# A change to a kernel

A Trainium2 kernel in raw Bass. Each change is traced through the code before it is run; then its result is given, and at the end why.

## The inputs

From the reference program:

~~~python
kernel_name = 'mk_adj_resnorm_d2_adj_r2_282e44'
~~~

The reference program's inputs, by name, type and shape:

~~~text
x: float32 [8, 1024, 128]
adj: float32 [1024, 1024]
L0_gnn_W1: float32 [128, 256]
L0_gnn_W2: float32 [256, 512]
L0_gnn_W3: float32 [512, 128]
L1_gnn_Wg0: float32 [128, 128]
L1_gnn_bg0: float32 [128]
L1_gnn_Wg1: float32 [128, 128]
L1_gnn_bg1: float32 [128]
L1_gnn_Wih: float32 [4, 512, 128]
L1_gnn_Whh: float32 [4, 512, 128]
L1_gnn_bih: float32 [4, 512]
L1_gnn_bhh: float32 [4, 512]
~~~

## The kernel

This version passes the check below. Parts that the changes do not touch are left out, as marked.

~~~python
from collections import namedtuple
from contextlib import ExitStack
import numpy as np
import concourse.bass as bass
import concourse.mybir as mybir
F32 = mybir.dt.float32
F32R = mybir.dt.float32r
I32 = mybir.dt.int32
ALU = mybir.AluOpType
ACT = mybir.ActivationFunctionType
P = 128
BANK = 512
# ... lines 13 to 24 left out
def build(nc, x, adj_t, w1, w2, w3, wg0, bg0, wg1, bg1, wih_t, whh_t, bih, bhh, xn, out):
    B, N, F = x.shape[0], P * x.shape[2], x.shape[3]
    H1, H2 = w1.shape[1], w2.shape[1]
    MT = N // P
# ... lines 29 to 35 left out
    with ctx:
# ... lines 37 to 64 left out
        s3 = sb("s3", [P, 2, MT, 2, F], F32R, r2_at)
# ... lines 66 to 74 left out
        S3_AT = {"B22": node_at, "T3": node_at + 4 * KB, "B11": r2_at, "T1": r2_at + 4 * KB, "T2": r2_at + 8 * KB,
                 "B21": r2_at + 12 * KB, "T4": big_at + 28 * KB}
# ... lines 77 to 145 left out
        x_diff = sem("x_diff")
# ... lines 147 to 158 left out
        a_mm, a_hi, a_lo = sem("a_mm"), sem("a_hi"), sem("a_lo")
# ... lines 160 to 168 left out
        gate_act = sem("gate_act")
        cell_done = sem("cell_done")
        tanh_done = sem("tanh_done")
        h_done = sem("h_done")
        runs_set = sem("runs_set")
        fin_mm = sem("fin_mm")
        fin_add = sem("fin_add")
        shift_set = sem("shift_set")
        out_ready = sem("out_ready")
        open_set = sem("open_set")
        out_early, out_done = sem("out_early"), sem("out_done")
# ... lines 180 to 186 stand in the diff
        X_FIRST, HALVED = 2, 4
        def prepared(name):
            return PRE.index(name) + 1
        def h2_names(e, half, g0, g1):
            return [f"{e} h2 {half} {g}" for g in range(g0, g1)]
        ORDER = (1, 5, 6, 3, 7, 2, 4)
        def seven(e):
            return [f"{e} P{v}" for v in ORDER]
        def w1_names(e, u0, u1):
            return [f"{e} w1 {u}" for u in range(u0, u1)]
        MM_MIDDLE = (h2_names(0, 0, 0, K3) + h2_names(0, 1, 0, 2) + ["0 s3 0"] + h2_names(0, 1, 2, K3)
                     + w1_names(1, 0, 2) + ["0 s3 1"] + w1_names(1, 2, 4))
        MM_H2 = h2_names(1, 0, 0, K3) + h2_names(1, 1, 0, 2) + ["1 s3 0"] + h2_names(1, 1, 2, K3)
        MM_TAIL = (MM_MIDDLE + seven(1)[:3] + ["flip 0 0", "flip 0 1"] + seven(1)[3:] + MM_H2
                   + ["flip 1 0", "1 s3 1", "s P1", "flip 1 1"] + seven("s")[1:] + ["back C12", "back C22", "back C11"])
        MM_TAIL_LAST = (MM_MIDDLE + seven(1) + MM_H2
                        + ["turn 0 0", "turn 1 0", "1 s3 1", "turn 0 1", "turn 1 1", "a3 first"]
                        + [f"a3 {u}" for u in range(A3)])
        PLAIN = ["0 C11", "0 C12", "0 C21", "0 C22"]
        MM_FIRST = ["x0 0", "x0 1", "x1 0", "x1 1"] + w1_names(0, 0, 4) + PLAIN + MM_TAIL
        MM_START = (["x P1", "back C21", "x P5", "x P6", "x P3", "x P7", "x P2"] + w1_names(0, 0, 2) + ["x P4"]
                    + w1_names(0, 2, 4) + seven(0))
        MM_NEXT, MM_LAST = MM_START + MM_TAIL, MM_START + MM_TAIL_LAST
        def c_names(e, *names):
            return [f"{e} {name}" for name in names]
        def hi_second(e, *names):
            return c_names(e, *names) + h2_names(e, 0, 0, K3) + h2_names(e, 1, 0, K3)
        C_ORDER = ("C12", "C22", "C11", "C21")
        X_H1 = ["x C12", "x C22", "0 h1 0", "0 h1 1", "x C11", "x C21", "0 h1 2", "0 h1 3", "w2 w3", "S1"] + PLAIN
        HI_H1 = ["1 raw 0", "1 raw 1", "1 B11", "1 T1", "1 raw 2", "1 raw 3", "1 T2", "1 B22", "1 p1", "1 T4",
                 "1 T3", "1 B21"]
# ... lines 218 to 224 stand in the diff
                    "x C21", "0 T2", "0 B22", "0 p1", "0 T4", "0 T3", "0 B21"]
        HI_NEXT = HI_START + hi_second(0, *C_ORDER) + HI_TAIL
        HI_LAST = (HI_START + hi_second(0, *C_ORDER) + HI_H1 + hi_second(1, *C_ORDER)
                   + ["s3 0 0", "s3 1 0", "s3 0 1", "s3 1 1", "n x"] + FROM_A11)
        LO_C = ("C12 sum", "C12", "C22 sum", "C22", "C11", "C21 sum", "C21")
        def lo_second(e, *names):
            return (c_names(e, *names)
# ... lines 232 to 241 stand in the diff
                    + h2_names(0, 1, 2, K3) + LO_TAIL)
        SUMS = ["sum a11 2", "sum a11 3", "sum 0", "sum 1", "sum 2", "sum 3"]
        BACK = ("C12", "C22", "C11", "C21")
        LO_START = [f"sum {name}" for name in BACK] + ["x q", "x r", "x C12 sum", "x C12", "x C22 sum", "x C22", "x C11", "0 T1 sum", "0 B11",
                           "x C21 sum", "0 T2 sum", "0 T1", "0 T4 sum", "0 T2", "0 T3 sum", "0 B22", "x C21", "0 q",
                           "0 T3", "0 B21", "0 T4", "0 r"]
        LO_NEXT = LO_START + lo_second(0, *LO_C) + LO_TAIL
        LO_LAST = (LO_START + lo_second(0, *LO_C) + LO_ONE + ["s3 0 0", "s3 1 0", "1 s3t 1", "s3 0 1", "s3 1 1", "n x"])
        TABLES = {"mm": (MM_FIRST, MM_NEXT, MM_LAST), "hi": (HI_FIRST, HI_NEXT, HI_LAST),
                  "lo": (LO_FIRST, LO_NEXT, LO_LAST)}
        def table(kind, it):
# ... lines 253 to 259 left out
        def reached(kind, it, name):
            names = table(kind, it)
            assert names.count(name) == 1, name
            return begun_at(kind, it) + (names.index(name) + 1)
        def reached_before(kind, it, name):
            names = TABLES[kind][1]
            return begun_at(kind, it) + (names.index(name) + 1 - len(names))
        def total_of(kind):
            return begun_at(kind, PAIRS - 1) + len(TABLES[kind][2])
        OF_X = {"B11": (1, 0), "B12": (0, 0), "B21": (1, 1), "B22": (0, 1)}
        def x_block(name):
            e, v = OF_X[name]
            return xp[:, e, v * QUARTER:(v + 1) * QUARTER, :].rearrange("p t c -> p (t c)")
# ... lines 273 to 284 left out
        BANK_OF = {"x0 0": 0, "x0 1": 1, "x1 0": 2, "x1 1": 3,
                   "x a": 0, "x e": 1, "x b": 2, "x c": 3, "0 w1 0": 4, "0 w1 1": 5, "0 w1 2": 6, "0 w1 3": 7,
                   "0 a": 0, "0 e": 1, "0 b": 2, "0 c": 3, "0 h2 0 0": 4, "0 h2 0 1": 5, "0 h2 0 2": 6, "0 h2 0 3": 7,
                   "0 h2 1 0": 0, "0 h2 1 1": 1, "0 s3 0": 3, "0 h2 1 2": 4, "0 h2 1 3": 5, "1 w1 0": 6, "1 w1 1": 7,
                   "0 s3 1": 2, "1 w1 2": 0, "1 w1 3": 1,
                   "1 a": 3, "1 e": 4, "1 b": 5, "1 c": 6, "1 h2 0 0": 7, "1 h2 0 1": 0, "1 h2 0 2": 1, "1 h2 0 3": 2,
                   "1 h2 1 0": 3, "1 h2 1 1": 4, "1 s3 0": 6, "1 h2 1 2": 7, "1 h2 1 3": 5,
                   "flip 0 0": 0, "flip 0 1": 1, "flip 1 0": 0, "flip 1 1": 1, "s a": 4, "s e": 5, "s b": 6, "s c": 7,
                   "back C12": 7, "back C22": 5, "back C11": 4, "back C21": 6,
                   "turn 0 0": 0, "turn 1 0": 1, "1 s3 1": 2, "turn 0 1": 3, "turn 1 1": 0,
# ... lines 295 to 297 left out
        def c_block(e, name, part):
            n = {"C11": (0, 0), "C12": (1, 0), "C21": (0, 1), "C22": (1, 1)}[name]
            if e == "s":
                return a3_out[:, ("C21", "C22", "C12", "C11").index(name), :]
            cols = slice(n[1] * BANK, (n[1] + 1) * BANK)
            if e == "x":
                if part == "raw":
                    return (node_raw, y1_raw)[n[0]][:, cols]
                return (node, y1)[n[0]][:, part, cols]
            return y2_raw[:, n[0], cols] if part == "raw" else y2[:, part, n[0], cols]
        BLOCK = {"B11": B11, "T1": T1, "T2": T2, "B22": B22, "T3": T3, "B21": B21, "T4": T4}
        def seven_block(e, name, part):
            if e == "s":
                return s7_raw[name][:] if part == "raw" else s7[name][:, part, :]
            return t7_raw[:, BLOCK[name], LO, :] if part == "raw" else t7[:, BLOCK[name], part, :]
        PLAIN_AT = {"C11": "a", "C12": "b", "C21": "e", "C22": "c"}
        def h1_part(of, part, u, t=None):
            one, other = ((B11, T3), (B21, B22))[u // 2]
# ... lines 316 to 328 left out
        def unit_at(slot, name, i):
            return units_of(slot).index((name, i))
# ... lines 331 to 389 left out
        def rows_ready(slot, t0, t1, back):
            e = slot - back
            if e == B - 1:
                return out_part[LAST_PARTS.index((t0, t1))]
            return rows_done[e - BY_PARTS] if e >= BY_PARTS else out_ready
        def parts_of(e):
            return sum(not isinstance(item, Step) and item[0] in ("scale", "shift") and slot - item[3] == e
# ... lines 397 to 401 left out
        def items(slot):
# ... lines 403 to 406 left out
            for i, item in enumerate(full):
# ... lines 408 to 425 left out
        def count(slot, name):
            return sum(item[0] == name for item in items(slot) if not isinstance(item, Step))
# ... lines 428 to 439 left out
        PER_SLOT = {
            "mm": lambda n: B_MM * (n < B),
            "lo": lambda n: (B_MM + splits(n)) * (n < B),
            "bias": lambda n: 2 * (n < B),
            "gate": lambda n: sum(len(gates_of(u.s)) for u in steps_of(n)),
            "unit": lambda n: len(steps_of(n)),
            "cell": lambda n: sum(cell_steps(u) for u in steps_of(n)),
# ... lines 447 to 449 left out
        AHEAD = {k: [sum(f(m) for m in range(n)) for n in range(SLOTS + 1)] for k, f in PER_SLOT.items()}
# ... lines 451 to 468 left out
        def before(slot, k, same):
            back, at = 0, k
            while True:
                own_steps = steps_of(slot - back)
                for i in range(at - 1, -1, -1):
                    if same(own_steps[i], back):
                        return sum(len(steps_of(slot - b)) for b in range(1, back + 1)) + k - i
# ... lines 476 to 541 left out
        def _(sp):
            def load_x(j):
                sp.dma_start(xp[:, j], x[j]).then_inc(x_in[j], 16)
            for m in range(MT):
                sp.dma_start(square_tile(m), adj_t[m * P:(m + 1) * P, :].rearrange("p (c n) -> p c n", c=2)
# ... lines 547 to 550 left out
                if m == 4:
                    sp.dma_start(w0_raw[:, 0:H1], w1).then_inc(w1_in, 16)
            sp.dma_start(w0_raw[:, H1:H1 + K2 * H2].rearrange("p (k g) -> p k g", k=K2),
                         w2.rearrange("(k p) g -> p k g", p=P)).then_inc(w0_in, 16)
            sp.dma_start(w0_raw[:, H1 + K2 * H2:].rearrange("p (k g) -> p k g", k=K3),
                         w3.rearrange("(k p) g -> p k g", p=P)).then_inc(w0_in, 16)
            for k, small in enumerate((wg0, wg1, bg0, bg1)):
                sp.dma_start(wg_raw[:, k, :], small).then_inc(lw_in, 16)
            sp.dma_start(lb_raw[:, 0, :], bih).then_inc(lw_in, 16)
            sp.dma_start(lb_raw[:, 1, :], bhh).then_inc(lw_in, 16)
            def load_pair(of):
                src = x[2 * of:2 * of + 2] if isinstance(of, int) else x[bass.ds(of * 2, 2)]
                sp.dma_start(xp[:], src.rearrange("b p t c -> p b t c")).then_inc(xp_in, 16)
            def store_pair(of):
                dst = xn[2 * of:2 * of + 2] if isinstance(of, int) else xn[bass.ds(of * 2, 2)]
# ... lines 566 to 579 stand in the diff
            sp.wait_ge(xn_out, 16 * (PAIRS - 1))
            load_pair(PAIRS - 1)
            sp.wait_ge(a_mm, reached("mm", PAIRS - 1, "1 P4"))
            for b in range(B - 2):
                sp.dma_start(xb[:, b], xn[b]).then_inc(xb_in, 16)
            sp.dma_start(lw_raw[:, 0:SKIPS, :], wih_t.rearrange("s f g -> f s g")).then_inc(lw_in, 16)
            sp.dma_start(lw_raw[:, SKIPS:, :], whh_t[1:].rearrange("s f g -> f s g")).then_inc(lw_in, 16)
            sp.wait_ge(a_mm, reached("mm", PAIRS - 1, "1 s3 1"))
            for m in range(MT):
                sp.dma_start(adj_raw[:, m, :], adj_t[m * P:(m + 1) * P, :]).then_inc(adj_in[m], 16)
            with sp.Fori(0, OUT_BEFORE_LATE) as b:
                sp.wait_ge(out_ready, b + 2)
                sp.dma_start(out[bass.ds(b, 1)].rearrange("b p t c -> p (b t) c"),
                             xb[:, bass.ds(b, 1)].rearrange("p b t c -> p (b t) c")).then_inc(out_early, 16)
            for b in range(OUT_BEFORE_LATE, B - 1):
                if b < BY_PARTS:
                    sp.wait_ge(out_ready, b + 2)
                else:
                    sp.wait_ge(rows_done[b - BY_PARTS], parts_of(b))
                sp.dma_start(out[b], xb[:, b]).then_inc(out_done, 16)
            for v, (t0, t1) in enumerate(LAST_PARTS):
                sp.wait_ge(out_part[v], 1)
                sp.dma_start(out[B - 1][:, t0:t1, :],
                             xb[:, B - 1, t0:t1, :]).then_inc(out_done, 16)
            sp.wait_ge(out_early, 16 * OUT_BEFORE_LATE)
            sp.wait_ge(out_done, 16 * (B - 1 + len(LAST_PARTS) - OUT_BEFORE_LATE))
        @block.gpsimd
        def _(pool):
            nc.gpsimd.memset(ident_f[:], 1.0).then_inc(eye_set, 1)
            pool.wait_ge(eye_set, 1)
            nc.gpsimd.affine_select(out=ident_f[:], in_=ident_f[:], compare_op=ALU.is_equal, fill=0.0,
                                    base=0, pattern=[[-1, P]], channel_multiplier=1).then_inc(eye_set, 1)
            def x_diffs(it):
# ... lines 613 to 625 stand in the diff
            back = 1
            for slot in range(back, SLOTS):
                steps = steps_of(slot)
                ready = max(k for k, u in enumerate(steps) if u.p == 1 and u.back == back)
                if slot - back < B - 2:
                    ready = max([ready] + [k for k, u in enumerate(steps) if (u.p, u.s) == (4, 2)])
                if slot - back == B - 2:
                    pool.wait_ge(out_early, 16 * OUT_BEFORE_LATE)
                pool.wait_ge(h_done, AHEAD["unit"][slot] + ready + 1)
                of, to = h_in(slot, back), runs_in(slot, back)
                for i in (HI, LO):
                    last = nc.gpsimd.tensor_copy(half_of_runs(to[:, i, :], 0), f32(spread(of, i * N, [[N // 2, 2]])))
                last.then_inc(runs_set, 1)
        @block.tensor
        def _(pe):
# ... lines 641 to 655 left out
            B_BLOCK = {1: "B11", 2: "B21", 3: "B22", 4: "T4", 5: "T1", 6: "T2", 7: "T3"}
# ... lines 657 to 664 left out
            def first_tiles():
                def hi_by_now(name):
                    pe.wait_ge(a_hi, prepared(name))
                def lo_by_now(name):
                    pe.wait_ge(a_lo, prepared(name))
# ... lines 670 to 675 left out
                def by_half(elem, m, half):
                    of, name = elem
                    product(bank(f"{name} {half}"), lambda i: of[:, i, m * P:(m + 1) * P],
                            lambda i: adj[:, i, m, half * BANK:(half + 1) * BANK],
                            False, True).then_inc(a_mm, 1)
# ... lines 681 to 737 left out
            def pair_products(it):
                first, last_pair = (isinstance(it, int) and it == 0), (isinstance(it, int) and it == PAIRS - 1)
                mm_names, lo_names = table("mm", it), table("lo", it)
                n_mm, waited = [4 if first else 0], [-1]
                def signals(last, name):
                    assert mm_names[n_mm[0]] == name, name
                    n_mm[0] += 1
                    last.then_inc(a_mm, 1)
                def lo_done(*names):
                    n = max(lo_names.index(name) for name in names)
                    if n > waited[0]:
                        waited[0] = n
                        pe.wait_ge(a_lo, reached("lo", it, lo_names[n]))
                def hi_done(name):
                    pe.wait_ge(a_hi, reached("hi", it, name))
                def w1_product(e, u):
                    lo_done((("x C12", "x C22"), ("x C11", "x C21"))[e][u // 2])
# ... lines 755 to 760 left out
                def plain_part(k, rows, half):
                    of, dst = ((B11, T3), (B21, B22))[rows][k], bank("0 " + (("a", "e"), ("b", "c"))[k][half])
# ... lines 763 to 768 left out
                def plain_adjacency():
                    for k in range(K2):
                        if k == 1:
                            lo_done("x C11", "x C21")
# ... lines 773 to 777 left out
                def adjacency(e):
                    lo_done(f"{e} B11")
# ... lines 780 to 782 left out
                    lo_done(f"{e} T1")
                    signals(block_product(bank(f"{e} e"), 5, True, e), f"{e} P5")
                    lo_done(f"{e} T2")
# ... lines 786 to 789 left out
                    lo_done(f"{e} B22")
                    signals(block_product(bank(f"{e} c"), 3, True, e), f"{e} P3")
                    lo_done(f"{e} r", f"{e} T3")
                    signals(block_product(bank(f"{e} b"), 7, False, e), f"{e} P7")
                    lo_done(f"{e} B21")
                    hi_done(f"{e} p1")
                    signals(block_product(bank(f"{e} a"), 2, False, e), f"{e} P2")
                    lo_done(f"{e} T4", f"{e} C22 sum")
                    signals(block_product(bank(f"{e} b"), 4, False, e), f"{e} P4")
                def h2_product(e, half, g):
                    lo_done(*((f"{e} C11", f"{e} C12") if half == 0 else (f"{e} C21", f"{e} C22")))
# ... lines 801 to 805 left out
                def s3_product(e, half):
                    for k in range(K3):
                        lo_done(f"{e} h2 {half} {k}")
                        last = product(bank(f"{e} s3 {half}"), lambda i: w3s[:, k, i, :],
                                       lambda i: h2[:, half, i, k, :], k == 0, k == K3 - 1)
                    signals(last, f"{e} s3 {half}")
# ... lines 812 to 819 left out
                def back_block(name):
                    signals(transposed(bank(f"back {name}"), c_block("s", name, "raw")), f"back {name}")
# ... lines 822 to 828 left out
                def a3_tile(m, u, t):
                    nt = (2 * u + t) * P
                    dst = bank(f"a3 {u}")[:, 2 * t * F:(2 * t + 2) * F]
                    for a, b in ((HI, HI), (HI, LO), (LO, HI)):
                        last = pe.matmul(dst, adj[:, a, m, nt:nt + P],
                                         s3[:, b, m, :, :].rearrange("p j c -> p (j c)"),
                                         start=(m == 0 and t == 0 and (a, b) == (HI, HI)),
                                         stop=(m == MT - 1 and a == LO), skip_group_check=True)
                    return last
                if first:
                    w1_product(0, 0)
                    w1_product(0, 1)
# ... lines 841 to 847 stand in the diff
                    signals(block_product(bank("x e"), 5, True), "x P5")
                    signals(block_product(bank("x b"), 6, True), "x P6")
                    signals(block_product(bank("x c"), 3, True), "x P3")
                    lo_done("x r")
                    signals(block_product(bank("x b"), 7, False), "x P7")
                    hi_done("x p1")
                    signals(block_product(bank("x a"), 2, False), "x P2")
                    w1_product(0, 0)
                    w1_product(0, 1)
                    lo_done("x C22 sum")
                    signals(block_product(bank("x b"), 4, False), "x P4")
                    w1_product(0, 2)
# ... lines 860 to 884 left out
                if last_pair:
# ... lines 886 to 889 left out
                    lo_done("s3 0 0", "s3 1 0")
                    for m in range(MT):
                        if m == 1:
                            turn_half(1, 1)
                        if m == QUARTER:
                            lo_done("s3 0 1", "s3 1 1")
# ... lines 896 to 906 left out
                else:
# ... lines 908 to 910 left out
                    lo_done("s C12 sum")
                    back_block("C12")
                    lo_done("s C22 sum")
                    back_block("C22")
                    hi_done("s C11")
                    back_block("C11")
# ... lines 917 to 931 left out
            def pe_slot(slot, turn):
                waited = [-B_MM - 1]
                def lo_reached(n):
                    if n > waited[0]:
                        waited[0] = n
                        pe.wait_ge(b_lo, ahead("lo", slot, turn, B_PRE + n))
                def bank_free(name, i):
# ... lines 939 to 942 left out
                    elif slot == 2:
                        lo_reached(b_lo_of(1, "wg1", i) - PER_SLOT["lo"](1))
# ... lines 945 to 948 left out
                if slot == 1:
                    pe.wait_ge(a_lo, total_of("lo") + len(SUMS))
                def hi_reached(n):
                    pe.wait_ge(b_hi, ahead("lo", slot, turn, B_PRE + n))
                k, gate, n_fin, begun = 0, 0, 0, False
                for item in items(slot):
# ... lines 955 to 1008 left out
                    elif item[0] == "adj_x":
# ... lines 1010 to 1014 left out
                        if slot > 0 and m0 == 0:
                            split = split_at(slot - 1) - PER_SLOT["lo"](slot - 1)
# ... lines 1017 to 1045 left out
                    elif item[0] == "rowsum":
                        pe.wait_ge(acc_lo, 1)
                        pe.wait_ge(const_set, 1)
                        for half in range(HALVES):
# ... lines 1050 to 1052 left out
                            for n, part in enumerate(parts):
# ... lines 1054 to 1111 left out
        def _(act):
# ... lines 1113 to 1126 left out
            def tile_hi(m):
# ... lines 1128 to 1130 left out
                else:
                    act.wait_ge(a_mm, total_of("mm"))
# ... lines 1133 to 1167 left out
            def pair(it):
# ... lines 1169 to 1174 left out
                def mm_done(name):
                    act.wait_ge(a_mm, reached("mm", it, name))
                def lo_done(name):
                    act.wait_ge(a_lo, reached("lo", it, name))
                def raw(e, u):
                    mm_done(f"{e} w1 {u}")
                    hi_of(f"{e} raw {u}", h1_part(t7_raw, LO, u), bank(f"{e} w1 {u}").rearrange("p (t k c) -> p t k c", t=2, k=2), ACT.Relu)
                def block_hi(e, name):
                    if name in ("B11", "B21", "B22"):
                        after = {"B11": "1 0", "B21": "1 1", "B22": "0 1"}[name] if e == "s" else "1" if name == "B11" else "3"
                        act.wait_ge(a_hi, reached("hi", it, f"{e} raw {after}"))
                    hi_of(f"{e} {name}", seven_block(e, name, HI), seven_block(e, name, "raw"), ACT.Copy)
                def sum_hi(e, name):
                    lo_done(f"{e} {name} sum")
                    block_hi(e, name)
                def part_p1(e):
                    mm_done(f"{e} P1")
                    hi_of(f"{e} p1", c_block(e, "C21", "raw"), bank(f"{e} a"), ACT.Copy)
                def c_hi(e, name):
# ... lines 1194 to 1196 left out
                    elif name == "C11":
                        mm_done(f"{e} P2")
                        hi_of(f"{e} C11", c_block(e, "C11", HI), bank(f"{e} a"), ACT.Copy)
                    else:
                        lo_done(f"{e} {name} sum")
                        hi_of(f"{e} {name}", c_block(e, name, HI), c_block(e, name, "raw"), ACT.Copy)
# ... lines 1203 to 1206 left out
                def turned_hi(e, half):
                    mm_done(f"turn {e} {half}")
                    hi_of(f"s3 {e} {half}", s3[:, HI, 4 * half:4 * half + 4, e, :],
                          bank(f"turn {e} {half}").rearrange("p (t c) -> p t c", t=4), ACT.Copy)
                def flip_raw(e, half):
                    mm_done(f"flip {e} {half}")
                    to = {(0, 0): "T3", (0, 1): "B22", (1, 0): "B11", (1, 1): "B21"}[e, half]
                    hi_of(f"s raw {e} {half}", seven_block("s", to, "raw"), bank(f"flip {e} {half}"), ACT.Copy)
                def x_hi_of(name):
                    v = {"B11": B11, "B22": B22, "B21": B21}[name]
                    hi_of(f"n {name}", t7[:, v, HI, :], x_block(name), ACT.Copy)
# ... lines 1218 to 1221 left out
                def adj_block_hi(name):
                    v, after = {"S1": (S1, "S1 sum"), "S2": (S2, "S3 sum"), "S4": (S4, "S4 sum")}[name]
                    lo_done(after)
                    hi_of(name, sx[:, v, HI, :, :], sx_raw[:, v, LO, :, :], ACT.Copy)
                if first:
                    for name, unit in (("x C12", "x0 0"), ("x C22", "x0 1")):
# ... lines 1228 to 1231 left out
                    for name, unit in (("x C11", "x1 0"), ("x C21", "x1 1")):
# ... lines 1233 to 1243 left out
                    c_hi(0, "C11")
                    c_hi(0, "C12")
                    c_hi(0, "C21")
                    c_hi(0, "C22")
                    adj_block_hi("S2")
                    h2_hi(0, 0, 0, K3)
                    mm_done("0 C21")
# ... lines 1251 to 1254 left out
                else:
                    part_p1("x")
                    c_hi("x", "C12")
                    c_hi("x", "C22")
                    c_hi("x", "C11")
                    raw(0, 0)
                    raw(0, 1)
                    block_hi(0, "B11")
                    sum_hi(0, "T1")
                    raw(0, 2)
                    raw(0, 3)
                    c_hi("x", "C21")
                    sum_hi(0, "T2")
                    block_hi(0, "B22")
                    part_p1(0)
                    sum_hi(0, "T4")
                    sum_hi(0, "T3")
                    block_hi(0, "B21")
                    c_hi(0, "C12")
                    c_hi(0, "C22")
                    c_hi(0, "C11")
                    c_hi(0, "C21")
                    h2_hi(0, 0, 0, K3)
                    h2_hi(0, 1, 0, K3)
                raw(1, 0)
                raw(1, 1)
                block_hi(1, "B11")
                sum_hi(1, "T1")
                raw(1, 2)
                raw(1, 3)
                sum_hi(1, "T2")
                block_hi(1, "B22")
                part_p1(1)
                sum_hi(1, "T4")
                sum_hi(1, "T3")
                block_hi(1, "B21")
                if not last_pair:
                    flip_raw(0, 0)
                    flip_raw(0, 1)
                    block_hi("s", "B22")
                c_hi(1, "C12")
                c_hi(1, "C22")
                c_hi(1, "C11")
                c_hi(1, "C21")
                h2_hi(1, 0, 0, K3)
                h2_hi(1, 1, 0, K3)
                if not last_pair:
                    flip_raw(1, 0)
                    block_hi("s", "B11")
                    sum_hi("s", "T1")
                    sum_hi("s", "T2")
                    sum_hi("s", "T3")
                    flip_raw(1, 1)
                    part_p1("s")
                    block_hi("s", "B21")
                    sum_hi("s", "T4")
                    act.wait_ge(xp_in, it * 32 + 16)
                    mm_done("1 s3 1")
                    x_hi_of("B11")
                    x_hi_of("B22")
                    x_hi_of("B21")
                    for v, name in enumerate(X_DIFFS):
                        act.wait_ge(x_diff, it * len(X_DIFFS) + (v + 1))
                        block_hi("n", name)
                    mm_done("s P2")
                    hi_of("s C11", c_block("s", "C11", "raw"), bank("s a"), ACT.Copy)
                else:
                    turned_hi(0, 0)
                    turned_hi(1, 0)
                    turned_hi(0, 1)
                    turned_hi(1, 1)
                    act.wait_ge(xb_in, 16 * (B - 2))
                    hi_of("n x", node[:, HI, :], xb[:, 0].rearrange("p t c -> p (t c)"), ACT.Copy)
                    tile_hi(0)
                    tile_hi(1)
                    for u in range(2):
                        mm_done("a3 first")
                        hi_of(f"from a11 {u}", from_a11[:, u, :], bank(f"a3 {u}"), ACT.Copy)
# ... lines 1333 to 1341 left out
            def act_slot(slot, turn):
                def hi_part(name, half, dst, func):
                    act.wait_ge(b_mm, ahead("mm", slot, turn, unit_at(slot, name, half) + 1))
# ... lines 1345 to 1407 left out
        def _(dve):
            def lo_part(dst, src, hi, done):
                nc.vector.tensor_tensor(dst, src, f32(hi), ALU.subtract).then_inc(done, 1)
            def lo_relu(dst, src, hi, done):
                nc.vector.scalar_tensor_tensor(out=dst, in0=src, scalar=0.0, in1=f32(hi), op0=ALU.max,
                                               op1=ALU.subtract).then_inc(done, 1)
# ... lines 1414 to 1461 left out
            def scale_rows(groups, at, done):
                dve.wait_ge(ln_step, at + LN_STEPS)
                for g, rows in groups:
                    last = nc.vector.tensor_scalar(rows, rows, mv[:, g, 0:1], newton[:, 1, g:g + 1],
                                                   ALU.subtract, ALU.mult)
# ... lines 1467 to 1470 left out
            def adj_lo(m, cols):
                lo_part(adj_part(LO, m, cols), cols(m), adj_part(HI, m, cols), a_lo)
            def x_part_lo(dst, src, hi):
                lo_part(dst, src.rearrange("p t c -> p (t c)"), hi, a_lo)
# ... lines 1475 to 1506 left out
            lo_part(w1s[:, LO, :], w0_raw[:, 0:H1], w1s[:, HI, :], a_lo)
            dve.wait_ge(a_hi, prepared("adj7"))
            adj_lo(7, whole)
            def pair(it):
                first, last_pair = (isinstance(it, int) and it == 0), (isinstance(it, int) and it == PAIRS - 1)
                names, n_lo = table("lo", it), [len(PRE) if first else 0]
# ... lines 1513 to 1515 left out
                def hi_done(name):
                    dve.wait_ge(a_hi, reached("hi", it, name))
                def mm_done(name):
                    dve.wait_ge(a_mm, reached("mm", it, name))
                def own_done(name):
                    dve.wait_ge(a_lo, reached("lo", it, name))
                def raw_of(name, e=None):
                    return seven_block(e, name, "raw")
                def block_sum_of(e, name, in0, in1):
                    counted(f"{e} {name} sum")
                    nc.vector.tensor_tensor(raw_of(name, e), in0, in1, ALU.subtract).then_inc(a_lo, 1)
                def t1_sum(e):
                    hi_done("s raw 1 0" if e == "s" else f"{e} raw 1")
                    block_sum_of(e, "T1", raw_of("T3", e), raw_of("B11", e))
                def t2_sum(e):
                    hi_done("s raw 0 1" if e == "s" else f"{e} raw 3")
                    own_done(f"{e} T1 sum")
                    block_sum_of(e, "T2", raw_of("B22", e), raw_of("T1", e))
                def t3_sum(e):
                    block_sum_of(e, "T3", raw_of("T3", e), raw_of("B22", e))
                def t4_sum(e):
                    if e == "s":
                        hi_done("s raw 1 1")
                    own_done(f"{e} T2 sum")
                    block_sum_of(e, "T4", raw_of("B21", e), raw_of("T2", e))
                def block_lo(e, name):
                    hi_done(f"{e} {name}")
                    counted(f"{e} {name}")
                    lo_part(seven_block(e, name, LO), raw_of(name, e), seven_block(e, name, HI), a_lo)
                def q_sum(e):
                    mm_done(f"{e} P5")
                    hi_done(f"{e} p1")
                    counted(f"{e} q")
                    nc.vector.tensor_tensor(c_block(e, "C22", "raw"), bank(f"{e} e"), c_block(e, "C21", "raw"),
                                            ALU.add).then_inc(a_lo, 1)
                def r_sum(e):
# ... lines 1552 to 1554 left out
                    nc.vector.tensor_tensor(c_block(e, "C12", "raw"), bank(f"{e} b"), c_block(e, "C22", "raw"),
                                            ALU.add).then_inc(a_lo, 1)
                def c_sum(e, name):
                    mm_done(f"{e} " + {"C12": "P3", "C22": "P7", "C21": "P4"}[name])
                    if name == "C12":
                        own_done(f"{e} r")
                    counted(f"{e} {name} sum")
                    nc.vector.tensor_tensor(c_block(e, name, "raw"), bank(f"{e} " + ("c" if name == "C12" else "b")),
                                            c_block(e, name, "raw"), ALU.add).then_inc(a_lo, 1)
                def c_lo(e, name):
                    hi_done(f"{e} {name}")
                    counted(f"{e} {name}")
                    lo_part(c_block(e, name, LO), bank(f"{e} a") if name == "C11" else c_block(e, name, "raw"),
                            c_block(e, name, HI), a_lo)
                def h2_lo(e, half, g0, g1):
                    for g in range(g0, g1):
                        hi_done(f"{e} h2 {half} {g}")
                        counted(f"{e} h2 {half} {g}")
                        lo_relu(h2[:, half, LO, g, :], bank(f"{e} h2 {half} {g}"), h2[:, half, HI, g, :], a_lo)
                def s3t_copy(e, half):
                    mm_done(f"{e} s3 {half}")
                    counted(f"{e} s3t {half}")
                    nc.vector.tensor_copy(s3t[:, e, half * BANK:(half + 1) * BANK], bank(f"{e} s3 {half}")).then_inc(a_lo, 1)
                def turned_lo(e, half):
                    hi_done(f"s3 {e} {half}")
                    counted(f"s3 {e} {half}")
                    lo_part(s3[:, LO, 4 * half:4 * half + 4, e, :],
                            bank(f"turn {e} {half}").rearrange("p (t c) -> p t c", t=4),
                            s3[:, HI, 4 * half:4 * half + 4, e, :], a_lo)
                def x_lo_of(name):
                    hi_done(f"n {name}")
                    counted(f"n {name}")
                    lo_part(t7[:, BLOCK[name], LO, :], x_block(name), t7[:, BLOCK[name], HI, :], a_lo)
                def h1_lo(u):
                    hi_done(f"0 h1 {u}")
                    counted(f"0 h1 {u}")
                    for t in range(2):
                        lo, hi = h1_part(t7, LO, u, t), h1_part(t7, HI, u, t)
                        src = bank(f"0 w1 {u}")[:, t * H1:(t + 1) * H1].rearrange("p (k c) -> p k c", k=2)
                        last = nc.vector.scalar_tensor_tensor(out=lo, in0=src, scalar=0.0, in1=f32(hi), op0=ALU.max,
                                                              op1=ALU.subtract)
                    last.then_inc(a_lo, 1)
                def adj_block_lo(name):
# ... lines 1598 to 1600 left out
                    lo_part(sx[:, v, LO, :, :], sx_raw[:, v, LO, :, :], sx[:, v, HI, :, :], a_lo)
                def plain_lo(name):
                    hi_done(f"0 {name}")
                    counted(f"0 {name}")
                    lo_part(c_block(0, name, LO), bank("0 " + PLAIN_AT[name]), c_block(0, name, HI), a_lo)
                if first:
                    for name, unit in (("C12", "x0 0"), ("C22", "x0 1")):
                        hi_done(f"x {name}")
                        counted(f"x {name}")
                        lo_part(c_block("x", name, LO), bank(unit), c_block("x", name, HI), a_lo)
                    h1_lo(0)
                    h1_lo(1)
                    for name, unit in (("C11", "x1 0"), ("C21", "x1 1")):
                        hi_done(f"x {name}")
                        counted(f"x {name}")
                        lo_part(c_block("x", name, LO), bank(unit), c_block("x", name, HI), a_lo)
# ... lines 1617 to 1620 left out
                    nc.vector.tensor_tensor(w2s[:, LO, :, :].rearrange("p k g -> p (k g)"), w0_raw[:, H1:H1 + K2 * H2],
                                            f32(w2s[:, HI, :, :]).rearrange("p k g -> p (k g)"), ALU.subtract)
                    lo_part(w3s[:, :, LO, :], w0_raw[:, H1 + K2 * H2:].rearrange("p (k g) -> p k g", k=K3),
                            w3s[:, :, HI, :], a_lo)
                    def sum_of(name, to, in0, in1, op):
                        counted(name)
                        nc.vector.tensor_tensor(to, in0, in1, op).then_inc(a_lo, 1)
                    raw_a11, raw_a21 = sx_raw[:, S4, HI, :, :], sx_raw[:, S2, HI, :, :]
                    raw_a12, raw_a22 = sx_raw[:, S4, LO, :, :], sx_raw[:, S2, LO, :, :]
                    sum_of("S1 sum", sx_raw[:, S1, LO, :, :], raw_a21, raw_a22, ALU.add)
                    own_done("S1 sum")
                    sum_of("S2 sum", sx_raw[:, S2, LO, :, :], sx_raw[:, S1, LO, :, :], raw_a11, ALU.subtract)
                    sum_of("S3 sum", s3_diff[:], raw_a21, raw_a11, ALU.subtract)
                    own_done("S2 sum")
                    sum_of("S4 sum", sx_raw[:, S4, LO, :, :], raw_a12, sx_raw[:, S2, LO, :, :], ALU.subtract)
                    adj_block_lo("S1")
                    plain_lo("C11")
                    plain_lo("C12")
                    plain_lo("C21")
                    plain_lo("C22")
# ... lines 1641 to 1644 left out
                    lo_part(adj[:, LO, 0:QUARTER, BANK:N], s3_diff[:], adj[:, HI, 0:QUARTER, BANK:N], a_lo)
# ... lines 1646 to 1650 left out
                else:
                    for name in BACK:
                        e, half = 0 if name[2] == "2" else 1, int(name[1]) - 1
                        dve.wait_ge(a_mm, reached("mm", it, "back C21") if name == "C21"
                                    else reached_before("mm", it, f"back {name}"))
                        if name == "C12":
                            dve.wait_ge(xp_in, it * 32)
                        counted(f"sum {name}")
                        rows = xp[:, e, half * QUARTER:(half + 1) * QUARTER, :].rearrange("p t c -> p (t c)")
                        nc.vector.tensor_tensor(rows, rows, bank(f"back {name}"), ALU.add).then_inc(a_lo, 1)
                    own_done("sum C21")
# ... lines 1662 to 1666 left out
                    c_sum("x", "C12")
                    c_lo("x", "C12")
                    c_sum("x", "C22")
                    c_lo("x", "C22")
                    c_lo("x", "C11")
                    t1_sum(0)
                    block_lo(0, "B11")
                    c_sum("x", "C21")
                    t2_sum(0)
                    block_lo(0, "T1")
                    t4_sum(0)
                    block_lo(0, "T2")
                    t3_sum(0)
                    block_lo(0, "B22")
                    c_lo("x", "C21")
                    q_sum(0)
                    block_lo(0, "T3")
                    block_lo(0, "B21")
                    block_lo(0, "T4")
                    r_sum(0)
                    scale_rows(pair_rows(), stats_at(it - 1), a_ln)
                def outputs(e):
                    c_sum(e, "C12")
                    c_lo(e, "C12")
                    c_sum(e, "C22")
                    c_lo(e, "C22")
                    c_lo(e, "C11")
                    c_sum(e, "C21")
                    c_lo(e, "C21")
# ... lines 1696 to 1702 left out
                block_lo(1, "B11")
                s3t_copy(0, 1)
                t2_sum(1)
                block_lo(1, "T1")
                t4_sum(1)
                block_lo(1, "T2")
                t3_sum(1)
                block_lo(1, "B22")
                q_sum(1)
                block_lo(1, "T3")
                block_lo(1, "B21")
                block_lo(1, "T4")
                r_sum(1)
                outputs(1)
                if not last_pair:
                    t1_sum("s")
                    block_lo("s", "B11")
                    s3t_copy(1, 1)
                    t2_sum("s")
                    block_lo("s", "T1")
                    t3_sum("s")
                    block_lo("s", "B22")
                    t4_sum("s")
                    block_lo("s", "T2")
                    block_lo("s", "T3")
                    block_lo("s", "B21")
                    q_sum("s")
                    block_lo("s", "T4")
                    dve.wait_ge(xp_in, it * 32 + 16)
                    mm_done("1 s3 1")
                    x_lo_of("B11")
                    r_sum("s")
# ... lines 1735 to 1741 stand in the diff
                    c_sum("s", "C21")
                else:
                    turned_lo(0, 0)
                    turned_lo(1, 0)
                    s3t_copy(1, 1)
                    turned_lo(0, 1)
                    turned_lo(1, 1)
                    hi_done("n x")
                    counted("n x")
                    lo_part(node[:, LO, :], xb[:, 0].rearrange("p t c -> p (t c)"), node[:, HI, :], a_lo)
                assert n_lo[0] == len(names)
            def stats_at(it):
                return it * LN_STEPS
            def last_sums():
                def own_at(name):
                    return total_of("lo") + SUMS.index(name) + 1
                dve.wait_ge(a_hi, reached("hi", PAIRS - 1, "from a11 1"))
# ... lines 1759 to 1761 left out
                for u in (2, 3):
                    nc.vector.tensor_tensor(rows_of(u), rows_of(u), from_a11[:, u - 2, :].rearrange(
                        "p (t j c) -> p j t c", t=2, j=2), ALU.add).then_inc(a_lo, 1)
                for u in range(A3):
                    dve.wait_ge(a_mm, reached("mm", PAIRS - 1, f"a3 {u}"))
                    if u >= 2:
                        dve.wait_ge(a_lo, own_at(f"sum a11 {u}"))
                    nc.vector.tensor_tensor(rows_of(u), rows_of(u), bank(f"a3 {u}").rearrange(
                        "p (t j c) -> p j t c", t=2, j=2), ALU.add).then_inc(a_lo, 1)
                dve.wait_ge(a_lo, own_at("sum 3"))
# ... lines 1772 to 1783 left out
            nc.vector.tensor_tensor(wgs[:, LO, :, :], wg_raw[:, 0:2, :], f32(wgs[:, HI, :, :]), ALU.subtract)
            nc.vector.tensor_tensor(bparts[:, LO, :, :], wg_raw[:, 2:4, :], f32(bparts[:, HI, :, :]),
                                    ALU.subtract)
# ... lines 1787 to 1811 left out
            def dve_slot(slot, turn):
                def hi_ready(n):
                    dve.wait_ge(b_hi, ahead("lo", slot, turn, B_PRE + n))
# ... lines 1815 to 1819 left out
                for item in items(slot):
                    if isinstance(item, Step) or item == ("end",):
# ... lines 1822 to 1847 left out
                        for v in ended:
# ... lines 1849 to 1867 left out
                            if v.s < v.p - 1:
                                to = hstep_in(v.stream)[:, :, span(v)]
                                hi, lo = to[:, HI], to[:, LO]
                            elif v.p == 1:
# ... lines 1872 to 1876 left out
                                hi, lo = to[:, HI], to[:, LO]
                            elif v.p == 2:
                                hi, lo = (half_of_runs(runs_in(slot, v.back)[:, i, :], 1) for i in (HI, LO))
                                h = (spread(full_in(slot, v.back), OPEN_BLOCK, [[2 * OPEN_BLOCK, 2]]) if kept else
                                     spread(gates_in(v.stream), GO * WIDE, [[N // BLOCKS, 2]]))
                            else:
                                hi, lo = (runs_in(slot, v.back)[:, i, :].rearrange(
# ... lines 1884 to 1892 left out
                            lo_part(lo, h, hi, h_done)
                            n_cell += 2
                            if (v.p, v.s) == (3, 2) and not kept:
                                dve.wait_ge(h_done, ahead("unit", slot, turn, n_ended))
                                hi, lo = (f32(runs_in(slot, v.back)[:, i, :]).rearrange(
                                    "q (a b v) -> q b a v", a=PER_BLOCK, v=PITCH)[:, 0:BLOCKS - 1, :, 0:RUN]
                                    for i in (HI, LO))
                                nc.vector.tensor_tensor(full_in(slot, v.back)[:].rearrange(
                                    "q (b v a) -> q b a v", b=BLOCKS, a=PER_BLOCK)[:, 0:BLOCKS - 1], hi, lo,
# ... lines 1902 to 1917 left out
                    elif item[0] == "rowsum":
                        dve.wait_ge(sum_hi, 1)
                        nc.vector.tensor_tensor(h0[:, LO, :], ps[:, 0:2, :].rearrange("p a c -> p (a c)"),
                                                f32(h0[:, HI, :]), ALU.subtract)
# ... lines 1922 to 1927 left out
                    elif item[0] == "wg0":
                        if slot == 0:
                            dve.wait_ge(bias_set, 1 + item[1])
                        dve.wait_ge(b_mm, ahead("mm", slot, turn, unit_at(slot, "wg0", item[1]) + 1))
# ... lines 1932 to 2008 left out
~~~

## The check

Each version is built for the chip and then run in the instruction-level simulator with its race detector on. The run must end, and the outputs must be finite and agree with the reference within bounds. A version can fail by a data race, a semaphore race, a deadlock, NaN or inf, wrong values, a read of memory that it has not written, or a refusal by the build. The simulator fills memory that was never written with NaN and refuses most reads of bytes that still belong to an earlier tile. The race detector takes semaphore waits and drains, with what follows from them, as order. Queue order serves between TensorE's matmuls and transposes, except in the row-tile case below; on another engine it does not order a compute instruction's write after an earlier compute instruction's read, whatever the distance. It also counts as data races, when nothing orders them, two engines on one PSUM bank and 32-partition quadrant, reads included; two matmuls from different row tiles of one tiling mode into one bank and quadrant; and two Pool instructions in which different Q7 cores both read or both write the same 16 partitions, the cores being counted from each operand's start partition. A wait on an engine's compute instruction covers its earlier compute instructions. Most reads of SBUF or PSUM bytes last written under another tensor's name are refused, padding included.

## Change 1, to the kernel above

~~~diff
--- before.py
+++ after.py
@@ -180,7 +180,7 @@
         out_part = [sem("out_part0"), sem("out_part1"), sem("out_part2")]
         rows_done = [sem("rows_done0"), sem("rows_done1")]
         A3 = MT // 2
-        B11, T1, T3, B21, B22, T2, T4 = range(7)
+        T1, T2, T4, B11, T3, B21, B22 = range(7)
         S1, S4, S2 = range(3)
         PRE = ["adj0 left", "x0 first", "adj0 right", "x1 first", "x0 rest", "adj1 left", "adj1 right",
                "adj2 left", "adj2 right", "x1 rest", "adj3 left", "adj3 right", "adj4", "adj5", "adj6", "w1", "adj7"]
@@ -218,7 +218,7 @@
         FROM_A11 = ["from a11 0", "from a11 1"]
         HI_TAIL = (HI_H1 + ["s raw 0 0", "s raw 0 1", "s B22"] + hi_second(1, *C_ORDER)
                    + ["s raw 1 0", "s B11", "s T1", "s T2", "s T3", "s raw 1 1", "s p1", "s B21", "s T4", "n B11",
-                      "n B22", "n B21", "n T1", "n T2", "n T3", "n T4", "s C11"])
+                      "n B22", "n B21", "n T1", "n T2", "n T4", "n T3", "s C11"])
         HI_FIRST = (PRE + X_H1 + ["S2"] + h2_names(0, 0, 0, K3) + ["S3"] + h2_names(0, 1, 0, 2) + ["S4"]
                     + h2_names(0, 1, 2, K3) + HI_TAIL)
         HI_START = ["x p1", "x C12", "x C22", "x C11", "0 raw 0", "0 raw 1", "0 B11", "0 T1", "0 raw 2", "0 raw 3",
@@ -232,10 +232,10 @@
                     + h2_names(e, 0, 0, K3) + h2_names(e, 1, 0, 2) + [f"{e} s3t 0"] + h2_names(e, 1, 2, K3))
         LO_ONE = (["1 T1 sum", "1 B11", "0 s3t 1", "1 T2 sum", "1 T1", "1 T4 sum", "1 T2", "1 T3 sum", "1 B22", "1 q",
                    "1 T3", "1 B21", "1 T4", "1 r"] + lo_second(1, *LO_C))
-        X_DIFFS = ("T1", "T2", "T3", "T4")
+        X_DIFFS = ("T1", "T2", "T4", "T3")
         LO_TAIL = LO_ONE + ["s T1 sum", "s B11", "1 s3t 1", "s T2 sum", "s T1", "s T3 sum", "s B22", "s T4 sum", "s T2",
-                            "s T3", "s B21", "s q", "s T4", "n B11", "s r", "n B22", "n B21", "n T1", "n T2", "n T3",
-                            "n T4", "s C12 sum", "s C22 sum", "s C21 sum"]
+                            "s T3", "s B21", "s q", "s T4", "n B11", "s r", "n B22", "n B21", "n T1", "n T2", "n T4",
+                            "n T3", "s C12 sum", "s C22 sum", "s C21 sum"]
         BLOCK_SUMS = ["S1 sum", "S2 sum", "S3 sum", "S4 sum"]
         before_sums = X_H1.index("S1")
         LO_FIRST = (PRE + X_H1[:before_sums] + BLOCK_SUMS + X_H1[before_sums:] + ["S2"] + h2_names(0, 0, 0, K3) + ["S3"] + h2_names(0, 1, 0, 2) + ["0 s3t 0", "S4"]
@@ -566,14 +566,14 @@
                 sp.dma_start(dst.rearrange("b p t c -> p b t c"), xp[:]).then_inc(xn_out, 16)
             sp.wait_ge(a_lo, prepared("x1 rest"))
             load_pair(1)
-            sp.wait_ge(a_lo, reached("lo", 0, "n T4"))
+            sp.wait_ge(a_lo, reached("lo", 0, "n T3"))
             load_pair(0)
             with sp.Fori(1, PAIRS - 1) as it:
                 sp.wait_ge(a_ln, it)
                 store_pair(it - 1)
                 sp.wait_ge(xn_out, 16 * it)
                 load_pair(it + 1)
-                sp.wait_ge(a_lo, reached("lo", it, "n T4"))
+                sp.wait_ge(a_lo, reached("lo", it, "n T3"))
                 load_pair(it)
             sp.wait_ge(a_ln, PAIRS - 1)
             store_pair(PAIRS - 2)
@@ -613,13 +613,14 @@
                 def raw(v):
                     return t7_raw[:, v, LO, :]
                 pool.wait_ge(xp_in, it * 32 + 16)
-                pool.wait_ge(a_mm, reached("mm", it, "1 s3 1"))
+                pool.wait_ge(a_mm, reached("mm", it, "1 s3 0"))
                 nc.gpsimd.tensor_tensor(raw(T1), x_block("B12"), x_block("B11"), ALU.subtract).then_inc(x_diff, 1)
                 pool.wait_ge(x_diff, it * len(X_DIFFS) + 1)
                 nc.gpsimd.tensor_tensor(raw(T2), x_block("B22"), raw(T1), ALU.subtract).then_inc(x_diff, 1)
-                nc.gpsimd.tensor_tensor(raw(T3), x_block("B12"), x_block("B22"), ALU.subtract).then_inc(x_diff, 1)
                 pool.wait_ge(x_diff, it * len(X_DIFFS) + 2)
                 nc.gpsimd.tensor_tensor(raw(T4), x_block("B21"), raw(T2), ALU.subtract).then_inc(x_diff, 1)
+                pool.wait_ge(a_mm, reached("mm", it, "s P5"))
+                nc.gpsimd.tensor_tensor(raw(T3), x_block("B12"), x_block("B22"), ALU.subtract).then_inc(x_diff, 1)
             x_diffs(0)
             with pool.Fori(1, PAIRS - 1) as it:
                 x_diffs(it)
@@ -841,7 +842,7 @@
                     w1_product(0, 2)
                     w1_product(0, 3)
                 else:
-                    pe.wait_ge(a_lo, reached_before("lo", it, "n T4"))
+                    pe.wait_ge(a_lo, reached_before("lo", it, "n T3"))
                     signals(block_product(bank("x a"), 1, True), "x P1")
                     pe.wait_ge(a_lo, reached_before("lo", it, "s C21 sum"))
                     back_block("C21")
@@ -1735,7 +1736,7 @@
                     x_lo_of("B22")
                     x_lo_of("B21")
                     for v, name in enumerate(X_DIFFS):
-                        dve.wait_ge(x_diff, it * len(X_DIFFS) + (2, 4, 3, 4)[v])
+                        dve.wait_ge(x_diff, it * len(X_DIFFS) + (2, 3, 3, 4)[v])
                         block_lo("n", name)
                     c_sum("s", "C12")
                     c_sum("s", "C22")
~~~

### Trace

**Step 1. The hunks in order.**
- Block numbering: `B11, T1, T3, B21, B22, T2, T4 = range(7)` becomes `T1, T2, T4, B11, T3, B21, B22 = range(7)`. This moves every block of `t7` and `t7_raw`.
- `HI_TAIL`: "n T4" now comes before "n T3". The length is unchanged.
- `X_DIFFS` and `LO_TAIL`: the same swap.
- sp: two waits move from "n T4" to "n T3", before `load_pair` rewrites `xp`.
- Pool `x_diffs`: the first wait goes from "1 s3 1" to "1 s3 0". T3 moves to the end, behind a new wait for "s P5".
- pe: the start of a pair waits for "n T3".
- dve: `x_diff` thresholds go from (2, 4, 3, 4) to (2, 3, 3, 4).

**Step 2. Geometry.** A block of `t7` has two parts, HI and LO, each of `BANK` = 512 four-byte values, so 4 KB per partition. Seven blocks fill 28 KB. `"T4": big_at + 28 * KB` puts one s block right behind 28 KB of the big region. `h2[:, half, part, k, :]` has 2 × 2 × 4 × 2 KB = 32 KB: half 0 is bytes 0–16 KB and half 1 is 16–32 KB (K3 = 4, from the bank names "0 h2 0 0" to "0 h2 0 3"). The allocation lines are left out. The printed waits fit `h2` lying over `t7`: `x_hi_of` runs only after `mm_done("1 s3 1")`, the last reader of `h2`, and the old `x_diffs` waited for the same product before it wrote `t7_raw`. Nothing else in "1 s3 1" concerns `t7`.

New offsets: T1 0–4, T2 4–8, T4 8–12, B11 12–16, T3 16–20, B21 20–24, B22 24–28 KB. Old offsets: B11 0–4, T1 4–8, T3 8–12, B21 12–16, B22 16–20, T2 20–24, T4 24–28 KB.

**Step 3. Does the earlier Pool start touch live `h2`?** Pool writes `raw(T1)`, `raw(T2)` and `raw(T4)` at 2–4, 6–8 and 10–12 KB after "1 s3 0". All three lie in half 0, and `s3_product(1, 0)` is the reader of half 0. ACT and DVE wrote half 0 before PE read it, through `lo_done(f"{e} h2 {half} {k}")`. The wait for "1 s3 0" closes it.

**Step 4. Does T3 on Pool clear half 1?** T3 LO is 18–20 KB, in half 1. "s P5" stands after "1 s3 1" in `MM_TAIL` ("flip 1 0", "1 s3 1", "s P1", "flip 1 1", then `seven("s")[1:]`, which starts with P5). The count covers it.

**Step 5. Pool's chain.** The increments are now T1 → 1, T2 → 2, T4 → 3, T3 → 4. T2 waits for 1, and T4 waits for 2. T3 reads only `xp`. ACT waits v+1, so T4 needs 3 and T3 needs 4. DVE's `x_lo` subtraction writes over the raw LO in place, so other readers of that raw must have finished: T1 is read by T2 (needs 2), T2 by T4 (needs 3), T4 by none (3), T3 by none (4). The tuple (2, 3, 3, 4) matches.

**Step 6. Could the "s P5" wait close a cycle?** PE reaches s P5 after `lo_done` for "s T1", which precedes every "n" item in `LO_TAIL`; "s T1" in `HI_TAIL` also precedes them. ACT stalls on `x_diff` only at n T1 and later. The flips and "s raw 1 1" come before that as well. P5 itself needs no n item. There is no cycle here.

**Step 7. Loads and pair start.** "n T3" is now last of the n items in `LO_TAIL`, and its wait implies `x_diff` 4, so Pool's last read of `xp` is done before `load_pair`. PE's `reached_before("lo", it, "n T3")` covers all seven blocks.

**Step 8. The other writers of `t7` under the new numbering.** In the first pair and in every later one, ACT runs `raw(1, 0)` and `raw(1, 1)` straight after the h2 work of e = 0. `raw` does `mm_done(f"{e} w1 {u}")` and then writes `h1_part(t7_raw, LO, u)`. `one, other = ((B11, T3), (B21, B22))[u // 2]` makes units 0 and 1 write B11 and T3. The bank view `"p (t k c) -> p t k c"` with k=2 splits each unit over both blocks.

PE order in `MM_MIDDLE`: …"0 s3 0", "0 h2 1 2", "0 h2 1 3", "1 w1 0", "1 w1 1", "0 s3 1", "1 w1 2", "1 w1 3". So "1 w1 0" is signalled before "0 s3 1" is issued, and "0 s3 1" reads `h2[:, 1, i, k, :]`, bytes 16–32 KB.

Old numbering: B11 LO at 2–4 KB and T3 LO at 10–12 KB, both in half 0, which "0 s3 0" had finished with. T1 at 4–8 KB, written by "1 T1 sum", was also in half 0. Of the `raw` writes for e = 1, only `raw(1, 2)` and `raw(1, 3)`, which wait for "1 w1 2" and "1 w1 3" after "0 s3 1", reached B22 in half 1. The old order thus fits this schedule exactly.

New numbering: T3 LO is 18–20 KB. Within half 1 that is part HI, k = 1 (16 KB + 1 × 2 KB). `s3_product(0, 1)` reads it at k = 1, as moving operand for i = HI.

**Step 9. Is there another wait between them?** ACT's earlier waits are for `0 h2 1 3` at most, a PE product before "1 w1 0". "0 s3 1" additionally waits for DVE's `0 h2 1 k` low parts, so it may well lag behind ACT's write. `raw` printed has no wait on "0 s3 1"; the first wait of ACT that covers it is `mm_done("1 w1 2")` in `raw(1, 2)`. `raw(1, 0)` and `raw(1, 1)` write T3 before it. The Trainium overview says engines run in parallel and synchronize only through semaphores, so nothing orders ACT's write after PE's read.

**Step 10. Remaining places.** At the start of a later pair, `raw(0, 0)` waits for "0 w1 0", after x P7 (T3) and x P1 (B11). x P4 is still to come and reads T4, a separate block. "1 T1 sum" now writes T1 at 2–4 KB, in half 0. `h1_part`'s body is left out; both its block pairs are adjacent and ascending in the new order.

**Step 11. Weighing.** The Pool half of the change closes on its counts. The renumbering places T3 in the half of `h2` that "0 s3 1" still reads while ACT's `raw(1, 0)` may write it. It arises in pair 0 already. Wrong values could follow, but the unordered pair is met first by the race detector. The remaining doubt is the unseen placement of `h2` over `t7`, which the waits and sizes strongly support. The forecast is a data race on SBUF.

Verdict before the run: it fails with a data race (chance of passing: 7 in 100).

### Result

The version failed with a data race.

~~~text
RaceCondition: Single-core race (core 0)
WRITE(t7_raw_53) without proper synchronization with prior op READ(h2_54) which is PE instruction #310, but this WRITE is only synchronized with PE instructions through #300.
Prior Instruction I-672 :  PE Matmult wait:S[a_lo]>=43 out=[dt.float32@ps_set+1024:[[4096, 128], [1, 512]]] in=[dt.float32r@h2_54_set+4608:[[8192, 128], [1, 512]], dt.float32r@w3s_88_set+256:[[1024, 128], [1, 128]]] start_tensor_calc=False stop_tensor_calc=False tile_size=(128, 128) tile_position=(0, 0) 
Current Instruction I-5076 : ACT Activation wait:S[a_mm]>=22 out=[dt.float32@t7_raw_53_set+3584:[[7168, 128], [128, 2], [1024, 2], [1, 128]]] in=[dt.float32@ps_set+3072:[[4096, 128], [1, 512]], 0, 1, 0] func=ActivationFunctionType.Relu  update:S[a_hi]++1
~~~

## Trying a fix

Steps 8 and 9 found this. The ACT write at t7_raw+3584 is "1 raw 0" into B11 and T3, after "1 w1 0", count 22. The PE read at h2+4608 is "0 s3 1", count 24. ACT must wait for that product.

~~~diff
--- before.py
+++ after.py
@@ -1278,4 +1278,5 @@
                     h2_hi(0, 0, 0, K3)
                     h2_hi(0, 1, 0, K3)
+                mm_done("0 s3 1")
                 raw(1, 0)
                 raw(1, 1)
~~~

The wait stands before both ACT writes, in every pair, and each mm table holds "0 s3 1" once. That product needs only the h2 parts of element 0, which ACT and DVE make earlier, and "1 w1 1" does not need ACT's next copies by the printed lines, so no cycle is expected. No count or space changes. The Pool order looks sound; unprinted placements and bank waits remain the risk. Chance of passing: 88 in 100.

The patched version passed the check.

The run confirms that a wait for "0 s3 1" ahead of `raw(1, 0)` is enough in the simulator; the patched version was not run on a chip. It cures the fault and keeps the whole change, giving up the overlap of ACT's first two copies with that product. Numbering T3 back into half 0 is another place to mend, but half 0 holds only four blocks, so another block would move into half 1 and its accesses would have to be checked. The forecast's "needs only the h2 parts" is false: `s3_product` also reads `w3s[:, k, i, :]`.

## Why change 1 failed

By the Trainium overview, engines are ordered only by semaphores, and unsynchronised access to the same memory is a real hazard. Before the change T3 lay wholly in half 0 of `h2`, whose reader "0 s3 0" precedes "1 w1 0", so the wait in `raw` already covered it. The change puts T3 LO into half 1, and that wait does not cover "0 s3 1". A chip could feed overwritten `h2` values to the product (not run).

The trace in hindsight. Steps 8 and 9 decided it, and both hold.

Step 2 rested on left-out allocation lines for `h2` lying over `t7`. The message settles it: `t7_raw_53` and `h2_54` share bytes, with row sizes of 7168 and 8192 elements, 28 and 32 KB. Step 5 names the wrong helper: for the four differences the in-place subtraction is `block_lo("n", name)`, while `x_lo_of` reads `xp`; its thresholds are right. The first result did not test the closures of the Pool waits and `x_diff` counts in steps 3 to 7. The patched version leaves those lines as they were and passed, so the check found no fault in them. The trace named no second fault, and none showed.

To carry over. When the blocks of a buffer that overlays another are renumbered, recompute the byte range of every access to every block, not only of the one the change is aimed at, and check that something orders it against each conflicting access to those bytes in the overlaid buffer, both the ones that must come before it and the ones that must come after.
